# A change to a kernel

A Trainium2 kernel in raw Bass. Each change is traced through the code before it is run; then its result is given, and at the end why.

## The inputs

From the reference program:

~~~python
kernel_name = 'mk_adj_ffn_d1_adj_r2_70d53b'
~~~

The reference program's inputs, by name, type and shape:

~~~text
x: float32 [16, 512, 128]
adj: float32 [16, 512, 512]
L0_gnn_w_se: float32 [3, 128]
L0_gnn_b_se: float32 [3]
L0_gnn_conv1_w: float32 [128, 128, 1]
L0_gnn_bn1_g: float32 [128]
L0_gnn_bn1_b: float32 [128]
L0_gnn_bn1_m: float32 [128]
L0_gnn_bn1_v: float32 [128]
L0_gnn_conv2_w: float32 [128, 128, 17]
L0_gnn_bn2_g: float32 [128]
L0_gnn_bn2_b: float32 [128]
L0_gnn_bn2_m: float32 [128]
L0_gnn_bn2_v: float32 [128]
L0_gnn_w_msg: float32 [128, 128]
L0_gnn_b_msg: float32 [128]
L0_gnn_w_ih: float32 [384, 256]
L0_gnn_b_ih: float32 [384]
L0_gnn_w_hh: float32 [384, 128]
L0_gnn_b_hh: float32 [384]
L0_ffn_gamma: float32 [128]
L0_ffn_beta: float32 [128]
L0_ffn_Wr: float32 [128, 8]
L0_ffn_br: float32 [8]
L0_ffn_W1: float32 [8, 128, 256]
L0_ffn_b1: float32 [8, 256]
L0_ffn_W2: float32 [8, 256, 128]
L0_ffn_b2: float32 [8, 128]
~~~

## The kernel

This version passes the check below. Parts that the changes do not touch are left out, as marked.

~~~python
from contextlib import ExitStack
import numpy as np
import concourse.bass as bass
from concourse import mybir
F32 = mybir.dt.float32
F32R = mybir.dt.float32r
U32 = mybir.dt.uint32
I32 = mybir.dt.int32
ALU = mybir.AluOpType
ACT = mybir.ActivationFunctionType
AX = mybir.AxisListType
P = 128
GRAPHS = 16
NODES = 512
NT = NODES // P
TOKENS = GRAPHS * NODES
# ... lines 17 to 20 left out
EXPERTS = 8
HALVES = 2
TOP = 2
EPS = 1e-5
TILE = 256
TT = TILE // P
# ... lines 27 to 29 left out
DENSE = 2
ROUTED = GRAPHS - DENSE
TILES = ROUTED * NODES * TOP // TILE + EXPERTS - 1
STREAMED = SLOTS * (GRAPHS - FIRST)
LAST = TILES - STREAMED
# ... lines 35 to 39 left out
DENSE_LOADS = ([(e, (0,)) for e in range(EARLY)] + [(e, (0, 1)) for e in range(EARLY, EXPERTS)] +
               [(e, (1,)) for e in range(EARLY)])
TAKEN = SLOTS * TILE
REGION = TOKENS + 4 * P
# ... lines 44 to 46 left out
DUMMY = EXPERTS * REGION
SE, CONV1, MSG = 0, 1, 2
CONV_A = 3
# ... lines 50 to 58 left out
B2_ROWS = W2 + 16
BLOCKS = B2_ROWS + 1
WCOLS = BLOCKS * P
HALF = NODES // 2
PADDED = NODES + 2 * PAD
# ... lines 64 to 69 stand in the diff
C_DU = C_TRI + P
C_DV = C_DU + 1
C_IOTA = C_DV + 1
# ... lines 73 to 77 left out
C_OH = C_TRI8 + EXPERTS * EXPERTS
C_SEL = C_OH + EXPERTS * EXPERTS
CCOLS = C_SEL + EXPERTS
B2_LO = 32
X_W2 = 4 * P
X_B1 = X_W2 + 2 * P
X_SEL = X_B1 + HALVES
X_OH = X_SEL + 1
XCOLS = X_B1 + 16
DENSE_BUFFERS = 3
# ... lines 88 to 93 left out
AT_SUM, AT_ROWS, AT_NORM, AT_ROUTE = 2, 7, 9, 11
# ... lines 95 to 123 left out
def gnn_moe(nc, x, x_t, adj_t, weights, vectors, consts, pads, routed, w_all, out):
    x_v = x.rearrange("g (t p) d -> g p t d", p=P)
    adj_v = adj_t.rearrange("g (t p) n -> g p t n", p=P)
    out_v = out[0:TOKENS, :].rearrange("(g t p) d -> g p t d", p=P, t=NT)
    with ExitStack() as ctx:
        def sb(name, shape, dt=F32):
            return ctx.enter_context(nc.sbuf_tensor(name, shape, dt))
        def bank(name):
            return ctx.enter_context(nc.psum_tensor(name, [P, 512], F32))
        def sem(name):
            return ctx.enter_context(nc.semaphore(name))
        with ExitStack() as early:
# ... lines 136 to 140 left out
            w_s = once("w_s", [P, EXPERTS, XCOLS], F32R)
# ... lines 142 to 148 left out
        pick_w = [sb(f"pick_w{i}", [P, TT, EXPERTS]) for i in range(4)]
        own_w = [sb(f"own_w{i}", [P, TT]) for i in range(4)]
        wd = [sb(f"wd{i}", [P, XCOLS], F32R) for i in range(DENSE_BUFFERS)]
        xd_h = [sb(f"xd_h{i}", [P, NODES], F32R) for i in range(DENSE)]
        xd_l = [sb(f"xd_l{i}", [P, NODES], F32R) for i in range(DENSE)]
        late_end = sb("late_end", [P, 1024])
        b2_raw = sb("b2_raw", [P, P])
        b2_r = sb("b2_r", [P, TT, P], F32R)
# ... lines 157 to 159 left out
        dv = sb("dv", [P, 10])
        cst = sb("cst", [P, CCOLS])
        tri_r = sb("tri_r", [P, P], F32R)
# ... lines 163 to 169 stand in the diff
        adj = sb("adj", [P, NT, NODES])
        st = sb("st", [P, 2, NT, 6])
        mv = sb("mv", [P, 2, NT, 2])
        ve = sb("ve", [P, 2 * NT])
        spare = sb("spare", [P, 2])
        rs = sb("rs", [P, 2 * NT])
# ... lines 176 to 196 left out
        both = tz[:, 0:HALF]
        gh = sb("gh", [P, NODES])
        gr = sb("gr", [P, NODES])
# ... lines 200 to 207 stand in the diff
        lg_s = sb("lg_s", [P, NT, EXPERTS])
        lg = sb("lg", [P, NT, EXPERTS])
        top = sb("top", [P, NT, 8])
# ... lines 211 to 247 left out
        parts = {
            "first": (SE, 3, w_raw[:, (TAPS + TAPS_B) * P:(TAPS + TAPS_B + 3) * P]),
            "conv_s": (CONV_S, TAPS_B, w_raw[:, TAPS * P:(TAPS + TAPS_B) * P]),
            "conv_a": (CONV_A, TAPS_A, w_raw[:, 0:TAPS_A * P]),
            "conv_b": (CONV_B, TAPS_B, w_raw[:, TAPS_A * P:TAPS * P]),
# ... lines 253 to 260 stand in the diff
        vec_loaded, ident_loaded, cst_loaded = sem("vec_loaded"), sem("ident_loaded"), sem("cst_loaded")
        conv_summed = sem("conv_summed")
        zeroed, rows_set, ones_set, half_set = sem("zeroed"), sem("rows_set"), sem("ones_set"), sem("half_set")
        dv_step, dv_pow = sem("dv_step"), sem("dv_pow")
        w1_loaded, w2_loaded, w1_hi, w12_ready, w12_stored = map(
            sem, ("w1_loaded", "w2_loaded", "w1_hi", "w12_ready", "w12_stored"))
        beta_set, pe_br, br_set, pe_b1, b1_set = map(sem, ("beta_set", "pe_br", "br_set", "pe_b1", "b1_set"))
        pads_stored, add_begun = sem("pads_stored"), sem("add_begun")
# ... lines 269 to 276 stand in the diff
        xnT_f32, xlT_f32, h1_f32, s_f32, msg_f32, msg_done, gap_tanh, uv_hi, exp_done = map(
            sem, ("xnT_f32", "xlT_f32", "h1_f32", "s_f32", "msg_f32", "msg_done", "gap_tanh", "uv_hi", "exp_done"))
        both_f32, xc_hi, nmp_hi, r_tanh, z_tanh, gh_f32, n_tanh = map(
            sem, ("both_f32", "xc_hi", "nmp_hi", "r_tanh", "z_tanh", "gh_f32", "n_tanh"))
        ln1_step, xl_ready, ln2_step, nb_done, xn_ready, x1_ready, rstd = map(
            sem, ("ln1_step", "xl_ready", "ln2_step", "nb_done", "xn_ready", "x1_ready", "rstd"))
        xlT_hi, xlT_split, odd_hi, odd_split = map(sem, ("xlT_hi", "xlT_split", "odd_hi", "odd_split"))
        rt_step, uv_split, a_prod, xc_pre, xc_split = map(
            sem, ("rt_step", "uv_split", "a_prod", "xc_pre", "xc_split"))
        diff_f32, diff_hi, diff_split = map(sem, ("diff_f32", "diff_hi", "diff_split"))
        nmp_split, gate_step, gru_step, xc_base = map(sem, ("nmp_split", "gate_step", "gru_step", "xc_base"))
        x1T_half, x1T_ready, wr_summed, wr_set = map(sem, ("x1T_half", "x1T_ready", "wr_summed", "wr_set"))
        root_step = sem("root_step")
        tab_step, xd_hi, xd_split = map(sem, ("tab_step", "xd_hi", "xd_split"))
        wd_in = [sem(f"wd_in{i}") for i in range(DENSE_BUFFERS)]
        xt_in = [sem(f"xt_in{i}") for i in range(RING)]
        w_in = [sem(f"w_in{i}") for i in range(RING)]
        pe_xtT, xT_hi, xT_split, pe_h, gelu_done, pe_y, own_step, own_done, y_done, added = map(
            sem, ("pe_xtT", "xT_hi", "xT_split", "pe_h", "gelu_done", "pe_y", "own_step", "own_done", "y_done", "added"))
        b2_loaded, b2_step = sem("b2_loaded"), sem("b2_step")
# ... lines 297 to 300 left out
        def is_graph(g, n):
            return isinstance(g, int) and g == n
        def flat(tile):
            return tile[:, :, :].rearrange("p t d -> p (t d)")
# ... lines 305 to 307 left out
        def x1_of(d):
            return x1 if d < ROUTED else x1_d[d - ROUTED]
        def router_first(d):
            return ROUTER_STEPS * min(d, ROUTED) + DENSE_STEPS * max(0, d - ROUTED)
# ... lines 312 to 328 left out
        def bank_set(m):
            return 0 if m < STREAMED else m % 2
# ... lines 331 to 334 left out
        def loads_in_order():
            at = [(last_of_load(k - DENSE_BUFFERS), 1, k) for k in range(DENSE_BUFFERS, len(DENSE_LOADS))]
            at += [(number.get(n - AHEAD, STREAMED), 0, n) for n in range(STREAMED, STREAMED + LAST)]
            return [entry[1:] for entry in sorted(at)]
        def run(iteration):
            for g in range(GRAPHS):
                iteration(g, tail=g > 0, more=g < GRAPHS - 1, moe=g >= FIRST)
        block = ctx.enter_context(nc.Block())
        @block.sync
        def _(sp):
            def load(name):
                first, blocks, raw = parts[name]
                sp.dma_start(raw, weights[:, first * P:(first + blocks) * P]).then_inc(w_loaded[name], 16)
            sp.dma_start(x_ln[:], x_v[0]).then_inc(x_ln_loaded, 16)
            sp.dma_start(vec[:], vectors).then_inc(vec_loaded, 16)
            sp.dma_start(cst[:, 0:P], consts[:, 0:P]).then_inc(ident_loaded, 16)
            for name in ("first", "conv_a", "conv_b"):
                load(name)
            sp.dma_start(cst[:, P:], consts[:, P:]).then_inc(cst_loaded, 16)
            sp.dma_start(adj[:], adj_v[0]).then_inc(adj_loaded, 16)
# ... lines 355 to 364 stand in the diff
                sp.dma_start(xt[j][:], routed[bass.ds(at, TILE), :].rearrange("(t p) c -> p t c", p=P)).then_inc(
                    xt_in[j], 16)
                sp.dma_start(w_t[j][:].bitcast(F32), w_all[bass.ds(e, 1), :, :].rearrange("e p h -> p (e h)")).then_inc(
                    w_in[j], 16)
            def choice(table, i):
                at = sp.value_load(t_start[table][0:1, i:i + 1], min_val=0, max_val=DUMMY + (LAST - 1) * TILE)
                e = sp.value_load(t_expert[table][0:1, i:i + 1], min_val=0, max_val=EXPERTS - 1)
                return at, e
# ... lines 373 to 378 left out
            def iteration(g, tail, more, moe):
                d = g - 1
                def batch_load(of, j):
                    n, slot, loads = tile_of(of, j)
                    if n >= RING:
                        sp.wait_ge(added, 16 * TT * (n - RING + 1))
# ... lines 385 to 390 stand in the diff
                    batch_load(g, 2)
                if tail:
                    sp.wait_ge(x1_ready, d + 1)
# ... lines 394 to 400 stand in the diff
                if more:
                    sp.wait_ge(a_prod, NT * g + NT)
# ... lines 403 to 422 left out
            sp.wait_ge(tab_step, TAB_STEPS * (ROUTED - 1 - TAB_FIRST) + LAST_STEPS)
            for e in range(EXPERTS):
                at = sp.value_load(t_pad[0:1, e:e + 1], min_val=e * REGION, max_val=e * REGION + TOKENS)
                sp.dma_start(routed[bass.ds(at, TILE), :], pads[0:TILE, :]).then_inc(pads_stored, 16)
            for i in range(2):
                sp.wait_ge(rows_out[i], 16 * NT * TOP * ((ROUTED + 1 - i) // 2))
            sp.wait_ge(pads_stored, 16 * (EXPERTS + 3))
            def last_loads(n):
                at, e = choice(2, n - STREAMED)
                if n < STREAMED + LANDED:
                    sp.wait_ge(added, 16 * TT * (n - LANDED + 1))
# ... lines 434 to 438 left out
                tile_loads(n % RING, at, e)
            for is_dense, i in loads_in_order():
                if is_dense:
                    dense_loads(i)
                else:
# ... lines 444 to 450 stand in the diff
        def _(pe):
            ident = cst[:, C_ID:C_ID + P]
# ... lines 453 to 455 left out
                return pe.matmul(psum, lo(w), rhs_h, start=False, stop=stop)
            def transposes(psum, tile):
# ... lines 458 to 463 stand in the diff
                return last
            def conv_sum(a, b):
                for i in range(a, b):
                    w = CONV_S + i if i < TAPS_B else CONV_A + i
                    last = product(C2[:, 0:HALF], w, cv_h[:, 2, i:i + HALF], cv_l[:, 2, i:i + HALF],
                                   start=(i == 0), stop=(i == TAPS_A - 1))
                if b == TAPS_A:
                    last.then_inc(pe_conv_s, 1)
            def conv_diff(a, b):
                for k in range(a, b):
                    h, i = divmod(k, TAPS_A)
                    last = product(C2[:, h * HALF:(h + 1) * HALF], CONV_A + k, cv_h[:, h, i:i + HALF],
                                   cv_l[:, h, i:i + HALF], start=(i == 0), stop=(k in (TAPS_A - 1, TAPS - 1)))
                if b == TAPS:
                    last.then_inc(pe_conv2, 1)
            def dist(j):
                pe.matmul(DIST[j][:], u_s[:, j * P:(j + 1) * P], v_s[:], start=True, stop=True).then_inc(pe_dist, 1)
            def turn(n, j, loads, s=0, free=1):
# ... lines 482 to 484 left out
                row_transposes(XT[s], xt[j], TT).then_inc(pe_xtT, 1)
            def hidden_products(psum, w, x_h, x_l):
                for h in range(HALVES):
# ... lines 488 to 490 left out
                    last = pe.matmul(half, w[:, (2 + h) * P:(3 + h) * P], x_h, start=False, stop=True)
# ... lines 492 to 505 left out
            def second(m, w):
# ... lines 507 to 512 left out
                for t in range(TT):
                    for h in range(HALVES):
                        last = pe.matmul(rows_of[:, t * P:(t + 1) * P], ge[m % 2][:, h, t * P:(t + 1) * P],
                                         w[:, X_W2 + h * P:X_W2 + (h + 1) * P].bitcast(F32), start=False,
                                         stop=(t == TT - 1 and h == HALVES - 1))
                last.then_inc(pe_y, 1)
            def first(g):
# ... lines 520 to 522 left out
                product(G0[:], CONV1, xlT_h[:], xlT_l[:]).then_inc(pe_conv1, 1)
            def head(g):
                if not is_graph(g, 0):
                    pe.wait_ge(r_tanh, g)
                product(G2[:], SE, xlT_h[:], xlT_l[:]).then_inc(pe_s, 1)
                if not is_graph(g, 0):
                    pe.wait_ge(z_tanh, g)
                product(G1[:], MSG, xlT_h[:], xlT_l[:]).then_inc(pe_msg, 1)
            def iteration(g, tail, more, moe):
# ... lines 532 to 537 left out
                def tile_b(j):
                    if moe:
                        second(tile_of(g, j)[0], w_t[tile_of(g, j)[1]])
# ... lines 541 to 547 stand in the diff
                                         start=True, stop=True)
                    last.then_inc(pe_b1, 1)
                tile_a(0)
                if is_graph(g, 0):
                    pe.wait_ge(w_lo_done["conv_s"], 1)
                    pe.wait_ge(w_lo_done["conv_a"], 1)
                pe.wait_ge(odd_split, g + 1)
                if tail:
                    pe.wait_ge(gate_step, 2 * d + 2)
# ... lines 557 to 563 stand in the diff
                pe.wait_ge(xlT_f32, g + 1)
                transposes(M, msg_f).then_inc(pe_msgT, 1)
                if is_graph(g, 0):
# ... lines 567 to 570 left out
                if is_graph(g, 0):
                    pe.wait_ge(rows_set, 1)
                if is_graph(g, 1):
# ... lines 574 to 582 stand in the diff
                tile_a(1)
                conv_diff(4, 14)
                tile_b(1)
                conv_diff(14, TAPS)
                if tail and d >= ROUTED:
                    pe.wait_ge(xn_ready, d + 1)
                    pe.wait_ge(exp_done, NT * g + 3)
                    row_transposes(G0, rows[d % 2], NT).then_inc(pe_xnT, 1)
                if is_graph(g, 0):
                    pe.wait_ge(w_lo_done["gates"], 1)
                pe.wait_ge(exp_done, NT * g + NT)
                product(G1[:], HH + 1, xlT_h[:], xlT_l[:], stop=False)
                product(G2[:], HH, xlT_h[:], xlT_l[:], stop=False)
                if tail and d >= ROUTED:
                    pe.wait_ge(xnT_f32, d - ROUTED + 1)
                product(G0[:], HH + 2, xlT_h[:], xlT_l[:]).then_inc(pe_hn, 1)
                if more:
# ... lines 600 to 612 stand in the diff
                    last = pe.matmul(G0[:], msg_t[:, j, :], ex[:, j, :], start=(j == 0), stop=(j == NT - 1))
                last.then_inc(pe_nmp, 1)
                tile_b(2)
                pe.wait_ge(xc_split, g + 1)
                product(G2[:], IH, xc_h[:], xc_l[:], start=False, stop=False)
# ... lines 618 to 623 stand in the diff
                              stop=True).then_inc(pe_rank, 1)
                pe.wait_ge(nmp_split, g + 1)
                product(G2[:], IH + 3, nm_h, nm_l, start=False).then_inc(pe_r, 1)
                product(G1[:], IH + 4, nm_h, nm_l, start=False).then_inc(pe_z, 1)
# ... lines 628 to 630 left out
                if tail and TAB_FIRST <= d < ROUTED:
                    pe.wait_ge(tab_step, TAB_STEPS * (d - TAB_FIRST) + 1)
                if tail:
                    pe.wait_ge(rt_step, router_first(d) + (ROUTER_STEPS - 2 if d < ROUTED else 1))
                product(C2[:], IH + 2, xc_h[:], xc_l[:], stop=False)
                product(C2[:], IH + 5, nm_h, nm_l, start=False).then_inc(pe_n, 1)
# ... lines 637 to 647 left out
            pe.matmul(H0[:, 32:32 + EXPERTS], ones_r[:].bitcast(F32), wr_g[:], start=True, stop=True).then_inc(wr_summed, 1)
            pe.wait_ge(ident_loaded, 16)
            pe.wait_ge(xl_ready, 1)
            transposes(M, flat(xl)).then_inc(pe_xT, 1)
# ... lines 652 to 661 left out
            for i in range(-2, len(items)):
                if i + 2 < len(items) and is_tile(items[i + 2]):
                    m, n, j, loads = items[i + 2]
                    turn(n, j, loads, bank_set(m), 1 + (n > STREAMED))
# ... lines 666 to 670 left out
                        dense_hidden(*items[i + 1])
                if 0 <= i < len(items):
                    item = items[i]
# ... lines 674 to 689 stand in the diff
                first, blocks, raw = parts[name]
                if name == "conv_s":
                    act.wait_ge(conv_summed, 1)
                else:
                    act.wait_ge(w_loaded[name], 16)
                nc.scalar.copy(w_hi[:, first * P:(first + blocks) * P], raw).then_inc(w_hi_done[name], 1)
            def turned(n, s=0, before=None):
# ... lines 697 to 699 left out
                nc.scalar.copy(xT_h[n % 2][:], XT[s][:, 0:TILE]).then_inc(xT_hi, 1)
            def gelu(m, w):
# ... lines 702 to 704 left out
                for h in range(HALVES):
                    last = nc.scalar.activation(ge[m % 2][:, h, :], HID[bank_set(m)][:, h * TILE:(h + 1) * TILE], ACT.Gelu,
                                                bias=w[:, X_B1 + h:X_B1 + h + 1].bitcast(F32))
                last.then_inc(gelu_done, 1)
            def normalized_rows(d):
                act.wait_ge(nb_done, d + 1)
                if d > 1:
                    act.wait_ge(rows_out[d % 2], 16 * NT * TOP * (d // 2))
# ... lines 713 to 726 stand in the diff
            def turned_hi(graph):
                act.wait_ge(pe_xT, graph + 1)
                nc.scalar.copy(xlT_h[:], M[:]).then_inc(xlT_hi, 1)
            def first(g):
                act.wait_ge(pe_conv1, g + 1)
                if not is_graph(g, 0):
                    act.wait_ge(diff_split, g)
                nc.scalar.activation(h1[:, PAD:PAD + NODES], G0[:], ACT.Relu, scale=dv[:, D_SC1:D_SC1 + 1],
                                     bias=dv[:, D_BI1:D_BI1 + 1]).then_inc(h1_f32, 1)
            def iteration(g, tail, more, moe):
# ... lines 737 to 745 left out
                act.wait_ge(pe_s, g + 1)
                nc.scalar.activation(s_f[0:64, :], G2[0:64, :], ACT.Identity, bias=vec[0:64, V_SE:V_SE + 1])
                nc.scalar.activation(s_f[64:P, :], G2[64:P, :], ACT.Square,
                                     bias=vec[64:P, V_SE:V_SE + 1]).then_inc(s_f32, 1)
                act.wait_ge(s_f32, g + 1)
                nc.scalar.copy(u_s[0:96, :], s_f[0:96, :])
                nc.scalar.copy(v_s[0:64, :], s_f[0:64, :])
                nc.scalar.copy(v_s[96:P, :], s_f[96:P, :]).then_inc(uv_hi, 1)
                tile_gelu(0)
                tile_turned(1)
                act.wait_ge(pe_msg, g + 1)
                nc.scalar.activation(msg_f, G1[:], ACT.Relu, bias=vec[:, V_BM:V_BM + 1]).then_inc(msg_f32, 1)
                act.wait_ge(xlT_split, g + 1)
                if tail:
# ... lines 760 to 766 stand in the diff
                if tail:
                    act.wait_ge(x1T_ready, d + 1)
                nc.scalar.activation(both, C2[:, 0:HALF], ACT.Identity, scale=dv[:, D_SC2:D_SC2 + 1],
                                     bias=dv[:, D_BI2:D_BI2 + 1]).then_inc(both_f32, 1)
                act.wait_ge(pe_msgT, g + 1)
                nc.scalar.copy(flat(msg_t), M[:]).then_inc(msg_done, 1)
                for j in range(NT):
                    act.wait_ge(pe_dist, NT * g + j + 1)
                    nc.scalar.activation(ex[:, j, :], DIST[j][:], ACT.Exp, scale=2.0).then_inc(exp_done, 1)
                if is_graph(g, 0):
                    act.wait_ge(w1_loaded, 16)
                    nc.scalar.activation(w_s[:, :, 0:2 * P], w1_raw[:].rearrange("p (e h) -> p e h", e=EXPERTS),
                                         ACT.Copy, scale=vec[:, V_GAMMA:V_GAMMA + 1]).then_inc(w1_hi, 1)
# ... lines 780 to 783 left out
                if tail and d >= ROUTED:
                    act.wait_ge(pe_xnT, d - ROUTED + 1)
                    nc.scalar.copy(xnT[:], G0[:]).then_inc(xnT_f32, 1)
# ... lines 787 to 791 left out
                act.wait_ge(xc_pre, g + 1)
# ... lines 793 to 822 left out
            for i in range(-2, len(items)):
                if i + 2 < len(items) and is_tile(items[i + 2]):
                    m, n, j, loads = items[i + 2]
                    turned(n, bank_set(m), number[n - 2] if n - 2 in number else n - 2)
                if i + 1 >= 0 and i + 1 < len(items):
# ... lines 828 to 830 left out
                        gelu(item[0], w_t[item[2]])
                    else:
# ... lines 833 to 839 stand in the diff
                    act.wait_ge(pe_xnT, DENSE)
                    act.wait_ge(xd_split, DENSE - 1)
                    nc.scalar.copy(xnT[:], C2[:]).then_inc(xnT_f32, 1)
                if i == AT_ROUTE + 1:
                    gap_weights(d)
        @block.gpsimd
        def _(pool):
            def add(n):
                j = n % RING
                pool.wait_ge(y_done, n + 1)
                if n > 0:
                    pool.wait_ge(added, 16 * TT * n)
                for t in range(TT):
# ... lines 853 to 918 left out
        def _(dve):
            def w_lo_part(name):
# ... lines 921 to 923 left out
                nc.vector.tensor_tensor(w_lo[:, cols], raw, w_hi[:, cols].bitcast(F32),
                                        ALU.subtract).then_inc(w_lo_done[name], 1)
            def split(src, dst_h, dst_l, hi_done, lo_done, g):
                nc.vector.tensor_copy(dst_h, src).then_inc(hi_done, 1)
                dve.wait_ge(hi_done, g + 1)
                nc.vector.tensor_tensor(dst_l, src, dst_h.bitcast(F32), ALU.subtract).then_inc(lo_done, 1)
            def stack(tile, src, pattern, a=0, b=P):
                return nc.vector.scalar_tensor_tensor(out=tile[a:b, :], in0=tile[a:b, :].bitcast(F32),
                                                      scalar=cst[a:b, pattern:pattern + 1], in1=src[a:b, :],
                                                      op0=ALU.mult, op1=ALU.add)
            def over(ap, axis, shape):
                return ap.unsqueeze(axis).broadcast_to(shape)
            def small_tables():
                nc.vector.tensor_copy(tri_r[:], cst[:, C_TRI:C_TRI + P])
                nc.vector.tensor_copy(tid[:], cst[:, C_TID:C_TID + NT])
                nc.vector.tensor_copy(t_d[:], cst[0:1, C_BASE:C_BASE + EXPERTS])
                nc.vector.tensor_copy(pre[:, NT, :], cst[:, C_START:C_START + EXPERTS])
                dve.wait_ge(pe_br, 1)
                nc.vector.tensor_tensor(br_b[:], H0[:, 16:16 + EXPERTS], vec[:, V_BR:V_BR + EXPERTS],
# ... lines 943 to 955 stand in the diff
                for t in range(NT):
                    last = nc.vector.bn_aggr(mv[:, which, t, :], st[:, which, t, :])
                last.then_inc(step, 1)
                dve.wait_ge(step, 3 * g + 2)
                nc.vector.tensor_scalar(ve[:, which * NT:(which + 1) * NT], mv[:, which, :, 1], scale, bias, ALU.mult,
                                        ALU.add).then_inc(step, 1)
            def roots(g, a, b):
                first = (2 + 3 * ROOT_STEPS) * g
                root, square, half = rs[:, a:b], rt_t[:, a:b], rt_h[:, a:b]
# ... lines 965 to 968 left out
                nc.vector.tensor_scalar(root.bitcast(I32), ve[:, a:b].bitcast(I32), -0.5, float(ROOT_MAGIC), ALU.mult,
                                        ALU.add).then_inc(root_step, 1)
                nc.vector.tensor_scalar(half, ve[:, a:b], -0.5, None, ALU.mult).then_inc(root_step, 1)
                for i in range(ROOT_STEPS):
# ... lines 973 to 975 left out
                    nc.vector.tensor_tensor(square, root, root, ALU.mult).then_inc(root_step, 1)
                    yield
                    dve.wait_ge(root_step, done + 1)
                    nc.vector.tensor_tensor(square, square, half, ALU.mult).then_inc(root_step, 1)
                    yield
                    dve.wait_ge(root_step, done + 2)
                    nc.vector.scalar_tensor_tensor(out=root, in0=square, scalar=1.5, in1=root, op0=ALU.add,
                                                   op1=ALU.mult).then_inc(root_step, 1)
# ... lines 984 to 991 left out
            def normalize_x(graph):
                if graph == 0:
                    dve.wait_ge(rstd, 1)
                for t in range(NT):
                    last = nc.vector.tensor_scalar(xl[:, t, :], x_ln[:, t, :], mv[:, 1, t, 0:1],
                                                   rs[:, NT + t:NT + t + 1], ALU.subtract, ALU.mult)
                last.then_inc(xl_ready, 1)
            def split_lo(graph):
                dve.wait_ge(xlT_hi, graph + 1)
                nc.vector.tensor_tensor(xlT_l[:], M[:], xlT_h[:].bitcast(F32), ALU.subtract).then_inc(xlT_split, 1)
            def router_steps(d):
                done = [0]
                def step(instruction, wait=True):
                    done[0] += 1
# ... lines 1006 to 1014 stand in the diff
                    for t in range(NT):
                        last = nc.vector.max(top[:, t, :], lg[:, t, :])
                    step(last)
                    step(nc.vector.tensor_tensor(gap[:], top[:, :, 0], top[:, :, 1], ALU.subtract), wait=False)
                    assert done[0] == ROUTER_GAP
                    for t in range(NT):
                        last = nc.vector.max_index(top_i[:, t, :], top[:, t, :], lg[:, t, :])
                    step(last)
                    step(nc.vector.tensor_copy(pick[:], top_i[:, :, 0:2]))
                    hots = hot[:, :, :, :].rearrange("p t k e -> p (t k) e")
                    picks = pick[:, :, :].rearrange("p t k -> p (t k)")
                    step(nc.vector.tensor_tensor(hots, over(cst[:, C_IOTA:C_IOTA + EXPERTS], 1, [P, NT * 2, EXPERTS]),
                                                 over(picks, 2, [P, NT * 2, EXPERTS]), ALU.is_equal))
                    if d >= ROUTED:
                        return
                    step(nc.vector.tensor_copy(pre[:, 0, :], pre[:, NT, :].bitcast(F32)), wait=False)
                    step(nc.vector.tensor_tensor(sel[:], hot[:, :, 0, :], hot[:, :, 1, :], ALU.add))
                    for t in range(NT):
                        step(nc.vector.tensor_tensor(pre[:, t + 1, :], pre[:, t, :].bitcast(F32),
                                                     sel[:, t, :].bitcast(F32), ALU.add), wait=(t < NT - 1))
                    assert done[0] == ROUTER_PRE
# ... lines 1036 to 1072 left out
                def step(instruction, wait=True, beside=None):
                    done[0] += 1
                    instruction.then_inc(tab_step, 1)
                    if wait:
                        if beside:
                            next(beside, None)
                        dve.wait_ge(tab_step, first + done[0])
# ... lines 1080 to 1129 left out
            def tile_lo(n, s=0):
                dve.wait_ge(xT_hi, n + 1)
                nc.vector.tensor_tensor(xT_l[n % 2][:], XT[s][:, 0:TILE], xT_h[n % 2][:].bitcast(F32),
                                        ALU.subtract).then_inc(xT_split, 1)
            def own_weight(n, j, loads):
                dve.wait_ge(w_in[j], loads)
                dve.wait_ge(xt_in[j], loads)
                nc.vector.tensor_tensor(pick_w[n % 4][:], xt[j][:, :, R_W:R_W + EXPERTS],
                                        over(w_t[j][:, X_OH:X_OH + EXPERTS].bitcast(F32), 1, [P, TT, EXPERTS]),
                                        ALU.mult).then_inc(own_step, 1)
# ... lines 1140 to 1144 left out
            def weigh(n, m=None):
# ... lines 1146 to 1149 left out
                nc.vector.tensor_tensor(y, YO[bank_set(m)][:, 0:TILE].rearrange("p (t d) -> p t d", t=TT),
                                        over(own_w[n % 4][:], 2, [P, TT, P]), ALU.mult).then_inc(y_done, 1)
            def dense_weigh(m, q, e, u, k, before):
                if before is None:
                    dve.wait_ge(xn_ready, ROUTED + q + 1)
                    dve.wait_ge(rt_step, router_first(ROUTED + q + 1))
                else:
                    dve.wait_ge(y_done, before + 1)
                dve.wait_ge(pe_y, m + 1)
# ... lines 1159 to 1166 stand in the diff
                nc.vector.tensor_copy(xd_h[q][:], xnT[:]).then_inc(xd_hi, 1)
                dve.wait_ge(xd_hi, q + 1)
                nc.vector.tensor_tensor(xd_l[q][:], xnT[:], xd_h[q][:].bitcast(F32), ALU.subtract).then_inc(xd_split, 1)
            def state_statistics(d):
                dve.wait_ge(x1_ready, d + 1)
                statistics(x1_of(d), 0, ln2_step, d, 1.0 + EPS, EPS * EPS)
            def shift(d):
                nc.vector.scalar_tensor_tensor(out=nb[:], in0=mv[:, 0, :, 0], scalar=-1.0, in1=rs[:, 0:NT],
                                               op0=ALU.mult, op1=ALU.mult).then_inc(nb_done, 1)
# ... lines 1176 to 1178 left out
            def differences(g):
                nc.vector.tensor_tensor(diff[:, 0, :], h1[:, 0:PADDED:2], h1[:, 1:PADDED:2], ALU.subtract)
                nc.vector.tensor_tensor(diff[:, 1, :], h1[:, 2:PADDED + 2:2], h1[:, 1:PADDED:2],
# ... lines 1182 to 1187 stand in the diff
                    choose, place = router_steps(d)
                    if TAB_FIRST <= d < ROUTED:
                        count = table_of(d)[0]
                if is_graph(g, 1):
                    dve.wait_ge(w1_hi, 1)
                    nc.vector.scalar_tensor_tensor(
# ... lines 1194 to 1215 stand in the diff
                def tile_own(j):
                    if moe:
# ... lines 1218 to 1223 left out
                if is_graph(g, 0):
                    dve.wait_ge(cst_loaded, 16)
                operands_lo(g)
                if is_graph(g, 0):
# ... lines 1228 to 1246 left out
                for j in range(NT):
                    dve.wait_ge(exp_done, NT * g + j + 1)
                    nc.vector.tensor_tensor(ex[:, j, :], ex[:, j, :], adj[:, j, :], ALU.mult).then_inc(a_prod, 1)
# ... lines 1250 to 1253 left out
                if tail:
                    dve.wait_ge(x1T_ready, d + 1)
                pairs = xc[:].rearrange("p (m h) -> p m h", h=2)
                nc.vector.tensor_tensor(pairs, xlT[:].rearrange("p (m h) -> p m h", h=2),
                                        both.unsqueeze(2).broadcast_to([P, HALF, 2]), ALU.add).then_inc(xc_base, 1)
                dve.wait_ge(pe_conv2, g + 1)
                dve.wait_ge(xc_base, g + 1)
                nc.vector.scalar_tensor_tensor(out=pairs, in0=C2[:].rearrange("p (h m) -> p m h", h=2),
                                               scalar=dv[:, D_SC2:D_SC2 + 1], in1=pairs, op0=ALU.mult,
                                               op1=ALU.add).then_inc(xc_pre, 1)
                if more and not is_graph(g, GRAPHS - 2):
                    statistics_x(g + 2)
                if more:
                    split_lo(g + 1)
                tile_weigh(1)
# ... lines 1269 to 1274 stand in the diff
                        dense_split(d - ROUTED)
                dve.wait_ge(nmp_hi, g + 1)
                nc.vector.tensor_tensor(nm_l, G0[:], nm_h.bitcast(F32), ALU.subtract).then_inc(nmp_split, 1)
                tile_split(3)
                tile_own(2)
                if tail:
                    place()
                    if TAB_FIRST <= d < ROUTED:
# ... lines 1283 to 1285 left out
                nc.vector.scalar_tensor_tensor(out=tr[:], in0=tr[:], scalar=1.0, in1=gh[:], op0=ALU.add,
                                               op1=ALU.mult).then_inc(gate_step, 1)
                dve.wait_ge(z_tanh, g + 1)
                nc.vector.scalar_tensor_tensor(out=gr[:], in0=tz[:], scalar=1.0, in1=xlT[:], op0=ALU.add,
                                               op1=ALU.mult).then_inc(gru_step, 1)
# ... lines 1291 to 1295 left out
                nc.vector.scalar_tensor_tensor(out=gr[:], in0=gr[:], scalar=0.5, in1=x_res[:], op0=ALU.mult,
# ... lines 1297 to 1299 left out
                nc.vector.tensor_tensor(tr[:], tr[:], C2[:], ALU.add).then_inc(gate_step, 1)
                tile_split(4)
                tile_own(3)
                dve.wait_ge(n_tanh, g + 1)
# ... lines 1304 to 1310 stand in the diff
                                               op1=ALU.add).then_inc(x1T_ready, 1)
                tile_weigh(3)
# ... lines 1313 to 1325 left out
            nc.vector.tensor_copy(beta_b[:], vec[:, V_BETA:V_BETA + 1].broadcast_to([P, P])).then_inc(beta_set, 1)
            nc.vector.tensor_scalar(wr_g[:], vec[:, V_WR:V_WR + EXPERTS], vec[:, V_GAMMA:V_GAMMA + 1], None,
                                    ALU.mult).then_inc(beta_set, 1)
            nc.vector.tensor_scalar(dv[:, D_N:D_N + 1], vec[:, V_HH + 2:V_HH + 3], 0.5, None,
                                    ALU.mult).then_inc(dv_step, 1)
# ... lines 1331 to 1356 left out
            choose, place = router_steps(d)
            sums = {}
            dve.wait_ge(pe_nmp, GRAPHS)
            for i in range(-2, len(items) + 1):
# ... lines 1361 to 1381 left out
                        pass
                    shift(d)
# ... lines 1384 to 1390 stand in the diff
    import concourse.bacc as bacc
    from concourse.bass_utils import run_bass_kernel_spmd
# ... lines 1393 to 1404 left out
    for gate in range(3):
        rows = slice(gate * P, (gate + 1) * P)
# ... lines 1407 to 1450 left out
~~~

## The check

Each version is built for the chip and then run in the instruction-level simulator with its race detector on. The run must end, and the outputs must be finite and agree with the reference within bounds. A version can fail by a data race, a semaphore race, a deadlock, NaN or inf, wrong values, a read of memory that it has not written, or a refusal by the build. The simulator fills memory that was never written with NaN and refuses most reads of bytes that still belong to an earlier tile.

## Change 1, to the kernel above

~~~diff
--- before.py
+++ after.py
@@ -64,6 +64,7 @@
 (V_G1, V_G2, V_V1, V_V2, V_B1, V_B2, V_M1, V_M2, V_IH, V_HH, V_GAMMA, V_BETA, V_SE, V_EB1, V_BR, V_BM,
  V_WR) = (0, 1, 2, 3, 4, 5, 6, 7, 8, 11, 14, 15, 16, 17, 33, 33 + EXPERTS, 34 + EXPERTS)
 VCOLS = V_WR + EXPERTS
+STATE = P + EXPERTS
 D_SC1, D_SC2, D_BI1, D_BI2, D_R, D_Z, D_P1, D_P2, D_N = range(9)
 C_ID = 0
 C_TRI = C_ID + P
@@ -163,7 +164,7 @@
         ones_r = sb("ones_r", [P, P], F32R)
         minus_half = sb("minus_half", [P, NT])
         wr_g = sb("wr_g", [P, EXPERTS])
-        wr_c = sb("wr_c", [P, EXPERTS])
+        ident_wr = sb("ident_wr", [P, STATE])
         br_b = sb("br_b", [P, EXPERTS])
         x_ln = sb("x_ln", [P, NT, P])
         x_res = sb("x_res", [P, NODES])
@@ -200,8 +201,8 @@
         nn = sb("nn", [P, NODES])
         x1T = sb("x1T", [P, NODES])
         xc = nn
-        x1 = sb("x1", [P, NT, P])
-        x1_d = [sb(f"x1_d{i}", [P, NT, P]) for i in range(DENSE - 1)] + [x1]
+        x1 = sb("x1", [P, NT, STATE])
+        x1_d = [sb(f"x1_d{i}", [P, NT, STATE]) for i in range(DENSE - 1)] + [x1]
         w_d = [sb(f"w_d{i}", [P, NT, EXPERTS]) for i in range(DENSE)]
         rows = [sb(f"row{i}", [P, NT, ROW]) for i in range(2)]
         xnT = sb("xnT", [P, NODES])
@@ -253,8 +254,9 @@
             "gates": (IH, 9, gates_raw[:]),
         }
         G0, G1, G2, H0, H1, Y, C2, M = (bank(n) for n in ("G0", "G1", "G2", "H0", "H1", "Y", "C2", "M"))
-        DIST = (G2, G1, G0, M)
-        LOGITS, RANKS, COUNTS = C2[:, 0:32], C2[:, 32:64], C2[:, 64:64 + EXPERTS]
+        DIST = (G1, G0, G2, M)
+        STATES, LAST_STATES = (G0, G2), (M, C2)
+        RANKS, COUNTS = C2[:, 32:64], C2[:, 64:64 + EXPERTS]
         XT, HID, YO = (H1, G2), (H0, G0), (Y, G1)
         w_loaded, w_hi_done, w_lo_done = (
             {name: sem(f"{what}_{name}") for name in parts} for what in ("w_loaded", "w_hi", "w_lo"))
@@ -269,8 +271,8 @@
         x_ln_loaded, x_res_loaded, adj_loaded, out_set = map(
             sem, ("x_ln_loaded", "x_res_loaded", "adj_loaded", "out_set"))
         rows_out = [sem(f"rows_out{i}") for i in range(2)]
-        pe_xnT, pe_xT, pe_conv1, pe_s, pe_msg, pe_router, pe_dist, pe_rank, pe_conv2, pe_msgT = map(
-            sem, ("pe_xnT", "pe_xT", "pe_conv1", "pe_s", "pe_msg", "pe_router", "pe_dist", "pe_rank",
+        pe_xnT, pe_xT, pe_conv1, pe_s, pe_msg, pe_dist, pe_rank, pe_conv2, pe_msgT = map(
+            sem, ("pe_xnT", "pe_xT", "pe_conv1", "pe_s", "pe_msg", "pe_dist", "pe_rank",
                   "pe_conv2", "pe_msgT"))
         pe_conv_s = sem("pe_conv_s")
         pe_nmp, pe_r, pe_z, pe_hn, pe_n, pe_outT = map(sem, ("pe_nmp", "pe_r", "pe_z", "pe_hn", "pe_n", "pe_outT"))
@@ -355,10 +357,10 @@
             load("gates")
             sp.wait_ge(xl_ready, 1)
             sp.dma_start(x_ln[:], x_v[1]).then_inc(x_ln_loaded, 16)
+            sp.dma_start(b2_raw[:], weights[:, B2_ROWS * P:(B2_ROWS + 1) * P]).then_inc(b2_loaded, 16)
             sp.dma_start(w1_raw[:], weights[:, W1 * P:(W1 + 16) * P]).then_inc(w1_loaded, 16)
             sp.dma_start(w_s[:, :, X_W2:X_W2 + 2 * P].bitcast(F32),
                          weights[:, W2 * P:(W2 + 16) * P].rearrange("p (e h) -> p e h", e=EXPERTS)).then_inc(w2_loaded, 16)
-            sp.dma_start(b2_raw[:], weights[:, B2_ROWS * P:(B2_ROWS + 1) * P]).then_inc(b2_loaded, 16)
             sp.dma_start(routed[DUMMY:DUMMY + TAKEN, :], pads[0:TAKEN, :]).then_inc(pads_stored, 16)
             sp.dma_start(out[TOKENS:TOKENS + TAKEN, :], pads[0:TAKEN, 0:P]).then_inc(out_set, 16)
             def tile_loads(j, at, e):
@@ -385,6 +387,8 @@
                     tile_loads(slot, *chosen[j])
                 if g == 1:
                     sp.wait_ge(w12_ready, 2)
+                    sp.wait_ge(w2_loaded, 16)
+                    sp.wait_ge(b1_set, 1)
                     sp.dma_start(w_all.rearrange("e p h -> p e h"), w_s[:].bitcast(F32)).then_inc(w12_stored, 16)
                 if moe:
                     sp.wait_ge(x1T_ready, d + 1)
@@ -394,7 +398,7 @@
                     if moe:
                         batch_load(g, 3)
                     if d < ROUTED:
-                        sp.dma_start(out_v[d], x1[:]).then_inc(out_set, 16)
+                        sp.dma_start(out_v[d], x1[:, :, 0:P]).then_inc(out_set, 16)
                 if g < GRAPHS - 2:
                     sp.wait_ge(xl_ready, g + 2)
                     sp.dma_start(x_ln[:], x_v[g + 2]).then_inc(x_ln_loaded, 16)
@@ -444,7 +448,7 @@
                     last_loads(i)
             for q in range(DENSE):
                 sp.wait_ge(y_done, max(item[0] for item in items if not is_tile(item) and item[1] == q) + 1)
-                sp.dma_start(out_v[ROUTED + q], x1_d[q][:]).then_inc(out_set, 16)
+                sp.dma_start(out_v[ROUTED + q], x1_d[q][:, :, 0:P]).then_inc(out_set, 16)
             sp.wait_ge(out_set, 16 * (GRAPHS + 1))
             sp.wait_ge(added, 16 * TT * (STREAMED + LAST))
         @block.tensor
@@ -458,6 +462,12 @@
                 for t in range(NT):
                     last = pe.transpose(psum[:, t * P:(t + 1) * P], tile[:, t * P:(t + 1) * P], ident)
                 return last
+            def states(banks):
+                for t in range(NT):
+                    at = t % 2 * STATE
+                    last = pe.matmul(banks[t // 2][:, at:at + STATE], x1T[:, t * P:(t + 1) * P], ident_wr[:], start=True,
+                                     stop=True)
+                last.then_inc(pe_outT, 1)
             def row_transposes(psum, tile, blocks):
                 for t in range(blocks):
                     last = pe.transpose(psum[:, t * P:(t + 1) * P], tile[:, t, 0:P], ident)
@@ -541,7 +551,7 @@
                 if is_graph(g, 2):
                     pe.wait_ge(b2_step, 2)
                 if is_graph(g, 1):
-                    pe.wait_ge(wr_set, 1)
+                    pe.wait_ge(wr_set, 2)
                     pe.wait_ge(w1_loaded, 16)
                     for n in range(16):
                         last = pe.matmul(H0[:, n:n + 1], w1_raw[:, n * P:(n + 1) * P], vec[:, V_BETA:V_BETA + 1],
@@ -557,7 +567,8 @@
                 conv_sum(0, 5)
                 if tail:
                     pe.wait_ge(x1T_ready, d + 1)
-                    transposes(G0, x1T).then_inc(pe_outT, 1)
+                    pe.wait_ge(s_f32, g + 1)
+                    states(STATES)
                 conv_sum(5, TAPS_A)
                 tile_b(0)
                 pe.wait_ge(msg_f32, g + 1)
@@ -574,9 +585,9 @@
                     pe.wait_ge(b1_set, 1)
                 pe.wait_ge(uv_split, g + 1)
                 dist(0)
+                if tail:
+                    pe.wait_ge(x1_ready, d + 1)
                 dist(1)
-                if tail:
-                    pe.wait_ge(x1_ready, d + 1)
                 dist(2)
                 pe.wait_ge(msg_done, g + 1)
                 dist(3)
@@ -600,13 +611,6 @@
                     pe.wait_ge(xl_ready, g + 2)
                     transposes(M, flat(xl)).then_inc(pe_xT, 1)
                 tile_a(2)
-                if tail:
-                    pe.wait_ge(x1T_ready, d + 1)
-                    pe.wait_ge(xc_pre, g + 1)
-                    for t in range(NT):
-                        last = pe.matmul(LOGITS[:, t * EXPERTS:(t + 1) * EXPERTS], x1T[:, t * P:(t + 1) * P], wr_c[:],
-                                         start=True, stop=True)
-                    last.then_inc(pe_router, 1)
                 pe.wait_ge(gh_f32, g + 1)
                 for j in range(NT):
                     pe.wait_ge(a_prod, NT * g + j + 1)
@@ -618,6 +622,7 @@
                 product(G1[:], IH + 1, xc_h[:], xc_l[:], start=False, stop=False)
                 if tail and d < ROUTED:
                     pe.wait_ge(rt_step, router_first(d) + ROUTER_PRE)
+                    pe.wait_ge(xc_pre, g + 1)
                     pe.matmul(COUNTS, ones_r[:], pre[:, NT, :], start=True, stop=True)
                     pe.matmul(RANKS, tri_r[:], sel[:].rearrange("p t e -> p (t e)"), start=True, stop=False)
                     pe.matmul(RANKS, ones_r[:], pre[:, 0:NT, :].rearrange("p t e -> p (t e)"), start=False,
@@ -674,16 +679,10 @@
                     second(item[0], w_t[item[2]] if is_tile(item) else wd[item[4] % DENSE_BUFFERS])
                 if i == AT_SUM:
                     pe.wait_ge(x1T_ready, g + 1)
-                    transposes(M, x1T).then_inc(pe_outT, 1)
+                    states(LAST_STATES)
                 if i == AT_NORM:
                     pe.wait_ge(xn_ready, g + 1)
                     row_transposes(C2, rows[g % 2], NT).then_inc(pe_xnT, 1)
-                if i == AT_ROUTE:
-                    pe.wait_ge(x1_ready, g + 1)
-                    for t in range(NT):
-                        last = pe.matmul(M[:, t * EXPERTS:(t + 1) * EXPERTS], x1T[:, t * P:(t + 1) * P], wr_c[:],
-                                         start=True, stop=True)
-                    last.then_inc(pe_router, 1)
         @block.scalar
         def _(act):
             def w_hi_part(name):
@@ -713,14 +712,19 @@
                 else:
                     act.wait_ge(zeroed, 3)
                 for t in range(NT):
-                    last = nc.scalar.activation(rows[d % 2][:, t, 0:P], x1_of(d)[:, t, :], ACT.Identity, scale=rs[:, t:t + 1],
+                    last = nc.scalar.activation(rows[d % 2][:, t, 0:P], x1_of(d)[:, t, 0:P], ACT.Identity, scale=rs[:, t:t + 1],
                                                 bias=nb[:, t:t + 1])
                 last.then_inc(xn_ready, 1)
-            def states(d, out_t):
+            def states(d, banks):
                 act.wait_ge(pe_outT, d + 1)
                 if x1_of(d) is x1:
                     act.wait_ge(out_set, 16 * min(d, ROUTED) + 16)
-                nc.scalar.copy(flat(x1_of(d)), out_t[:]).then_inc(x1_ready, 1)
+                    if d > 0:
+                        act.wait_ge(rt_step, router_first(min(d, ROUTED) - 1) + 1)
+                for i in range(2):
+                    last = nc.scalar.copy(x1_of(d)[:, 2 * i:2 * i + 2, :],
+                                          banks[i][:, 0:2 * STATE].rearrange("p (t d) -> p t d", t=2))
+                last.then_inc(x1_ready, 1)
             def gap_weights(d):
                 act.wait_ge(rt_step, router_first(d) + ROUTER_GAP)
                 nc.scalar.activation(gap_t[:], gap[:], ACT.Tanh, scale=0.5).then_inc(gap_tanh, 1)
@@ -760,7 +764,7 @@
                     act.wait_ge(gru_step, 2 * d + 1)
                 nc.scalar.copy(xlT[:], M[:]).then_inc(xlT_f32, 1)
                 if tail:
-                    states(d, G0)
+                    states(d, STATES)
                 if is_graph(g, 0):
                     w_hi_part("gates")
                 act.wait_ge(pe_conv_s, g + 1)
@@ -833,7 +837,7 @@
                         act.wait_ge(wd_in[item[4] % DENSE_BUFFERS], 16 * (item[4] // DENSE_BUFFERS + 1))
                         gelu(item[0], wd[item[4] % DENSE_BUFFERS])
                 if i == AT_SUM:
-                    states(d, M)
+                    states(d, LAST_STATES)
                 if i == AT_ROWS:
                     normalized_rows(d)
                 if i == AT_NORM:
@@ -943,13 +947,14 @@
                                         ALU.add).then_inc(br_set, 1)
                 dve.wait_ge(br_set, 1)
                 dve.wait_ge(wr_summed, 1)
-                nc.vector.scalar_tensor_tensor(out=wr_c[:], in0=H0[:, 32:32 + EXPERTS], scalar=-1.0 / P, in1=wr_g[:],
-                                               op0=ALU.mult, op1=ALU.add).then_inc(wr_set, 1)
+                nc.vector.scalar_tensor_tensor(out=ident_wr[:, P:STATE], in0=H0[:, 32:32 + EXPERTS], scalar=-1.0 / P,
+                                               in1=wr_g[:], op0=ALU.mult, op1=ALU.add).then_inc(wr_set, 1)
+                nc.vector.tensor_copy(ident_wr[:, 0:P], cst[:, C_ID:C_ID + P]).then_inc(wr_set, 1)
             def carry_wait():
                 nc.vector.memset(spare[:], 0.0)
             def statistics(src, which, step, g, scale, bias):
                 for t in range(NT):
-                    last = nc.vector.bn_stats(st[:, which, t, :], src[:, t, :])
+                    last = nc.vector.bn_stats(st[:, which, t, :], src[:, t, 0:P])
                 last.then_inc(step, 1)
                 dve.wait_ge(step, 3 * g + 1)
                 carry_wait()
@@ -1006,9 +1011,8 @@
                     instruction.then_inc(rt_step, 1)
                     if wait:
                         dve.wait_ge(rt_step, router_first(d) + done[0])
-                def choose(logits=LOGITS):
-                    dve.wait_ge(pe_router, d + 1)
-                    step(nc.vector.tensor_tensor(lg_s[:], logits.rearrange("p (t e) -> p t e", t=NT),
+                def choose():
+                    step(nc.vector.tensor_tensor(lg_s[:], x1_of(d)[:, :, P:STATE],
                                                  over(rs[:, 0:NT], 2, [P, NT, EXPERTS]), ALU.mult))
                     step(nc.vector.tensor_tensor(lg[:], lg_s[:], over(br_b[:], 1, [P, NT, EXPERTS]), ALU.add))
                     carry_wait()
@@ -1159,8 +1163,8 @@
                 for i in range(TT):
                     t = u * TT + i
                     last = nc.vector.scalar_tensor_tensor(
-                        out=x1_d[q][:, t, :], in0=YO[bank_set(m)][:, i * P:(i + 1) * P],
-                        scalar=w_d[q][:, t, e:e + 1], in1=x1_d[q][:, t, :], op0=ALU.mult, op1=ALU.add)
+                        out=x1_d[q][:, t, 0:P], in0=YO[bank_set(m)][:, i * P:(i + 1) * P],
+                        scalar=w_d[q][:, t, e:e + 1], in1=x1_d[q][:, t, 0:P], op0=ALU.mult, op1=ALU.add)
                 last.then_inc(y_done, 1)
             def dense_split(q):
                 dve.wait_ge(xnT_f32, q + 1)
@@ -1182,6 +1186,17 @@
                                     ALU.subtract).then_inc(diff_f32, 1)
                 dve.wait_ge(diff_f32, g + 1)
                 split(diff[:], cv_h[:, 0:2, :], cv_l[:, 0:2, :], diff_hi, diff_split, g)
+            def expert_sides():
+                nc.vector.tensor_copy(w_s[:, :, X_SEL].bitcast(F32), cst[:, C_SEL:C_SEL + EXPERTS])
+                nc.vector.tensor_copy(w_s[:, :, X_OH:X_OH + EXPERTS].bitcast(F32),
+                                      cst[:, C_OH:C_OH + 64].rearrange("p (e f) -> p e f", f=EXPERTS))
+                nc.vector.memset(w_s[:, :, X_OH + EXPERTS:].bitcast(F32), 0.0).then_inc(w12_ready, 1)
+                dve.wait_ge(b2_loaded, 16)
+                nc.vector.tensor_copy(b2_r[:], b2_raw[:].unsqueeze(1).broadcast_to([P, TT, P])).then_inc(b2_step, 1)
+                dve.wait_ge(b2_step, 1)
+                low = slice(B2_LO, 2 * B2_LO)
+                nc.vector.tensor_tensor(b2_r[low, :, :], b2_raw[low, :].unsqueeze(1).broadcast_to([B2_LO, TT, P]),
+                                        b2_r[low, :, :].bitcast(F32), ALU.subtract).then_inc(b2_step, 1)
             def iteration(g, tail, more, moe):
                 d = g - 1
                 if tail:
@@ -1194,22 +1209,11 @@
                         out=w_s[:, :, 2 * P:4 * P], in0=w1_raw[:].rearrange("p (e h) -> p e h", e=EXPERTS),
                         scalar=vec[:, V_GAMMA:V_GAMMA + 1], in1=w_s[:, :, 0:2 * P].bitcast(F32), op0=ALU.mult,
                         op1=ALU.subtract).then_inc(w12_ready, 1)
-                    dve.wait_ge(w2_loaded, 16)
                     dve.wait_ge(pe_b1, 1)
                     nc.vector.tensor_tensor(w_s[:, :, X_B1:X_B1 + HALVES].bitcast(F32),
                                             H0[:, 0:16].rearrange("p (e h) -> p e h", h=HALVES),
                                             vec[:, V_EB1:V_EB1 + 16].rearrange("p (e h) -> p e h", h=HALVES),
                                             ALU.add).then_inc(b1_set, 1)
-                    nc.vector.tensor_copy(w_s[:, :, X_SEL].bitcast(F32), cst[:, C_SEL:C_SEL + EXPERTS])
-                    dve.wait_ge(b2_loaded, 16)
-                    nc.vector.tensor_copy(b2_r[:], b2_raw[:].unsqueeze(1).broadcast_to([P, TT, P])).then_inc(b2_step, 1)
-                    dve.wait_ge(b2_step, 1)
-                    low = slice(B2_LO, 2 * B2_LO)
-                    nc.vector.tensor_tensor(b2_r[low, :, :], b2_raw[low, :].unsqueeze(1).broadcast_to([B2_LO, TT, P]),
-                                            b2_r[low, :, :].bitcast(F32), ALU.subtract).then_inc(b2_step, 1)
-                    nc.vector.tensor_copy(w_s[:, :, X_OH:X_OH + EXPERTS].bitcast(F32),
-                                          cst[:, C_OH:C_OH + 64].rearrange("p (e f) -> p e f", f=EXPERTS))
-                    nc.vector.memset(w_s[:, :, X_OH + EXPERTS:].bitcast(F32), 0.0).then_inc(w12_ready, 1)
                 def tile_split(j):
                     if (moe and (j < SLOTS or more)) or (g == FIRST - 1 and j == SLOTS):
                         tile_lo(tile_of(g, j)[0])
@@ -1269,6 +1273,8 @@
                 dve.wait_ge(xc_hi, g + 1)
                 nc.vector.scalar_tensor_tensor(out=xc_l[:], in0=xc[:], scalar=0.0, in1=xc_h[:].bitcast(F32),
                                                op0=ALU.max, op1=ALU.subtract).then_inc(xc_split, 1)
+                if is_graph(g, 0):
+                    expert_sides()
                 if tail:
                     choose()
                     if d >= ROUTED:
@@ -1304,7 +1310,7 @@
                 nc.vector.scalar_tensor_tensor(out=tz[:], in0=tz[:], scalar=-1.0, in1=nn[:], op0=ALU.add,
                                                op1=ALU.mult).then_inc(gru_step, 1)
                 if tail:
-                    dve.wait_ge(pe_router, d + 1)
+                    dve.wait_ge(pe_outT, d + 1)
                 dve.wait_ge(gru_step, 2 * g + 2)
                 dve.wait_ge(x1T_half, g + 1)
                 nc.vector.scalar_tensor_tensor(out=x1T[:], in0=tz[:], scalar=-0.5, in1=gr[:], op0=ALU.mult,
@@ -1384,7 +1390,7 @@
                 if i == AT_NORM + 1:
                     dense_split(DENSE - 1)
                 if i == AT_ROUTE + 1:
-                    choose(M[:, 0:NT * EXPERTS])
+                    choose()
                 if i == AT_ROUTE + 2:
                     place()
 def kernel(**inputs):
~~~

### Trace

1. Hunks in order.
- STATE = P + EXPERTS = 136.
- `wr_c` [P,8] becomes `ident_wr` [P,136].
- `x1` and `x1_d` rows grow from 128 to 136.
- DIST goes from (G2,G1,G0,M) to (G1,G0,G2,M). STATES=(G0,G2) and LAST_STATES=(M,C2) are new, LOGITS goes.
- Semaphore `pe_router` is removed.
- SP: the b2 load moves ahead of w1; the w_s store gains waits on `w2_loaded` and `b1_set`; the out stores slice 0:P.
- PE: `states` is added; `wr_set` is awaited at 2; `s_f32` is awaited; `x1_ready` moves before dist(1); both router blocks go; `xc_pre` is awaited before COUNTS.
- ACT: `states` copies two banks and adds an `rt_step` wait.
- DVE: `ident_wr` is built in two writes; `bn_stats`, `choose` and `dense_weigh` are re-sliced; `expert_sides` moves to graph 0; the x1T write waits on `pe_outT`.

2. Shapes. `banks[t // 2][:, at:at + STATE]` gives t=0: bank 0 cols 0:136; t=1: bank 0 cols 136:272; t=2 and t=3: the same in bank 1. 272·4 = 1088 bytes, inside a 2048-byte bank. The product is x1T_block.T @ [I | wr_c], so cols 0:128 are the transposed state and 128:136 the logits. Operands are fp32 in SBUF, output fp32 in PSUM. The second start=True clears the bank's written bits; does it hurt t=0? The Trainium skill's PSUM page says only bits are cleared, never data, and nothing accumulates onto t=0, so its values stand.

3. `ident_wr` contents. Cols P:STATE are written first, then 0:P, each incrementing `wr_set`; PE waits for 2 in its g==1 block, ahead of `states(STATES)` in that iteration. The copy reads cst[:, 0:P], whose DMA is `ident_loaded`, not `cst_loaded`. Does DVE know it landed? `wr_summed` comes before PE's `pe.wait_ge(ident_loaded, 16)`, so it does not help. The call site of `small_tables` is left out. Its first copies read the region under `cst_loaded`, whose printed DVE wait sits in iteration 0, just before `operands_lo(g)`. By then the graph 0 chain exists: ident_loaded → PE transposes → `pe_xT` → ACT `xlT_hi` → DVE `split_lo`. The printed lines are consistent with an ordered read, though the call itself is unseen.

4. G0 and G2 at `states(STATES)`, g=1. G0 last held conv1, read by ACT into h1; PE has waited `odd_split` 2, which follows h1. G2 last held SE, read by two ACT activations; the second increments `s_f32`, ScalarE's queue is strict FIFO, and PE waits `s_f32` 2. G2 is therefore free because of the new line. Could waiting on `s_f32` here cycle? ACT reaches it from `pe_s` g+1, produced by `head`, queued earlier; printed ACT work that needs `pe_outT` comes later. Lines 737 to 745 are left out, and no printed line makes a cycle.

5. DIST. dist(0) writes G1, last read by the msg activation; PE waited `msg_f32` g+1. dist(1) writes G0 and dist(2) G2, both read by ACT `states`; `pe.wait_ge(x1_ready, d + 1)` now stands before both. The increment is on the second copy, after the first in the FIFO. At g=0 no states exist: G0 is covered by `odd_split` 1, G2 by `uv_split` 1. Later, at g=15, `exp_done` 4·15+3 precedes the row transposes into G0, now DIST[1], read by the second exp: 62 ≤ 63. G1 and G2 products follow `exp_done` NT·g+NT. Does ACT need dist(1) before it reaches `states`? The exps come after `states` in its stream, and the old code already blocked dist(2), hence tile_a(1), on `x1_ready`. No new cycle appears.

6. x1 reuse. Writer is ACT `states(d)`. Readers of x1 for d-1:
- the out DMA: `out_set` 16·d+16. At d=15 the value is 16·14+16=240, equal to the initial 16 plus 14 stores.
- `bn_stats`: followed by `nb_done`, which ACT awaited in `normalized_rows`.
- `normalized_rows` itself: same engine, which alone is no order; ACT's `xc_hi` increment comes after it, DVE waits for that before `choose`, and ACT waits for the `rt_step` of the first step there.
- new: `choose` reading P:STATE, whose first step brings `rt_step` to router_first(d-1)+1.

ACT waits for that value: d=1 gives 1, d=13 gives router_first(12)+1, d=15 gives router_first(13)+1, the last routed user of x1. d=14 uses x1_d[0], first written then. The steps belong to an earlier DVE iteration, so no deadlock follows.

7. `choose` without `pe_router`. It reads x1's last 8 columns and rs. `state_statistics(d)` waits `x1_ready` d+1, and rs derives from those statistics, so the same queue has already observed the copy. Step counts are unchanged, so ROUTER_GAP and ROUTER_PRE still assert.

8. The removed PE block carried `x1T_ready` and `xc_pre`. The first is now awaited at `states`. The second guarded C2; RANKS and COUNTS have an explicit `xc_pre` wait, and the IH+2 product into C2 comes after `xc_split`, which depends on `xc_pre` through `xc_hi`. The last x1T reader is now `states`, so `dve.wait_ge(pe_outT, d + 1)` closes the overwrite.

9. Last section. M was DIST[3], consumed by exp. C2 last held the n gate, consumed by the DVE add before `x1T_ready` 16, which PE awaits at i==2. At i==9 the row transposes overwrite C2; `xn_ready` 16 follows ACT's copy in FIFO order. `choose()` at i==12 reads SBUF only, after the rs that row normalization needed.

10. w_s. At g=0 DVE writes X_SEL, X_OH and the tail columns: offsets X_B1+2, +3..+10, +11..+15. ACT writes 0:2P, the w2 DMA writes X_W2 up to X_B1, the g=1 ops write 2P:4P and X_B1..+1. All are disjoint. `w12_ready` now counts the memset, then the g=1 subtraction. Value 2 no longer implies `b1_set` or `w2_loaded`; SP waits on both explicitly. Both increments are from DVE, so no ambiguity arises.

11. b2. `expert_sides` waits `b2_loaded` 16; its DMA is issued in the SP preamble after `xl_ready` 1, before any g=0 result it could depend on. PE awaits `b2_step` 2 at g==2, still met. b2_raw and b2_r are allocated after `late_end`, outside the early stack. `cst_loaded` was awaited earlier in iteration 0.

12. Space. `ident_wr` adds 512 bytes and the two state tiles 128 each, 768 bytes per partition. The total cannot be formed from the printed allocations.

13. Weighing. No failing access was found. The riskiest new access is PE writing G2 for the states just after SE used it, closed by `pe.wait_ge(s_f32, g + 1)`; next is ACT overwriting the logits columns, closed by the `rt_step` wait. Residual risk is the unseen call of `small_tables` and the space total. The forecast is that the version passes.

Verdict before the run: it passes the check (chance of passing: 85 in 100).

### Result

The version passed the check. It also gave the right result on a Trainium2 chip.

## Why change 1 passed

A near version failed with a data race:

~~~text
PsumBankConflict: PSUM bank conflict (core 0): PE WRITE(G2) and the earlier Activation READ(G2) both use PSUM bank 2, partitions 0-31, and nothing orders them: the earlier instruction is Activation instruction #30 and engine PE is only synchronized with Activation instructions through #29.
Prior Instruction I-6715 : ACT Activation wait:S[pe_s]>=2 out=[dt.float32@ex_set+512:[[2048, 64], [1, 512]]] in=[dt.float32@G2_set:[[512, 64], [1, 512]], dt.float32@vec_set+16:[[50, 64], [1, 1]], 1, 0] func=ActivationFunctionType.Identity 
[cut]
~~~

From that version to this one:

~~~diff
--- before.py
+++ after.py
@@ -568,4 +568,5 @@
                 if tail:
                     pe.wait_ge(x1T_ready, d + 1)
+                    pe.wait_ge(s_f32, g + 1)
                     states(STATES)
                 conv_sum(5, TAPS_A)
~~~

The change makes PE write the states of t=2 and t=3 into G2, through `STATES = (G0, G2)`. That comes soon after SE used the bank: `head` puts the SE product there, and ACT reads it twice, as Identity on partitions 0 to 63 and Square on 64 to 127. Only the Square carries `s_f32`. Before `states(STATES)`, PE also waits on `odd_split`, `gate_step` and `x1T_ready`, none of which is shown to follow those reads of the same graph. `pe.wait_ge(s_f32, g + 1)` does follow them, since the Trainium skill describes ScalarE's queue as strict FIFO.

The near version differs by that line alone. Its message names a PE write to G2 against the ACT Identity read waiting on `pe_s` at 2, so g=1; PE was synchronized only through ACT #29, the read is #30. The PE instruction is not printed; it is likely the t=2 matmul of `states`. The deciding rule, from the message and the skill's PSUM page, is that two engines may not touch one bank and quadrant unordered.

On the reading side, `pe.wait_ge(x1_ready, d + 1)` now stands before `dist(1)` and `dist(2)` rewrite G0 and G2. The router's old `xc_pre` guard on C2 reappears before COUNTS.

The trace in hindsight. The forecast was right. Step 4 decided it and named the exact line that the near version lacks. The recounts hold: 136·2·4 = 1088 bytes in a bank, `out_set` 16·14+16 = 240, exp 62 within 63, and 512+128+128 = 768 added bytes. Step 3 rested on the unseen call of `small_tables`, step 4 partly on the left-out ACT lines and on `odd_split` following h1, and step 12 on an unprinted total. The pass settles these for the checker: the build found space, no deadlock arose and no race was reported. The separate chip run gave the right result. Removing the `rt_step` wait of step 6, or either new SP wait of step 10, is not run.

To carry over. When a product is moved into a PSUM bank that another engine has just been reading, check that the writing engine waits on an increment that follows the last of those reads in the same iteration, not merely on the readiness of its own operands.
